# A change to a kernel

A Trainium2 kernel in raw Bass. Each change is traced through the code before it is run; then its result is given, and at the end why.

## The inputs

The reference program's inputs, by name, type and shape:

~~~text
dense_ctx: float32 [1024, 16]
ids: int32 [1024, 39]
tbl_0: float32 [1250, 16]
tbl_1: float32 [12500, 16]
tbl_2: float32 [125000, 16]
tbl_3: float32 [1000, 16]
tbl_4: float32 [125000, 16]
tbl_5: float32 [1250, 16]
tbl_6: float32 [125000, 16]
tbl_7: float32 [1250, 16]
tbl_8: float32 [125000, 16]
tbl_9: float32 [1000, 16]
tbl_10: float32 [125000, 16]
tbl_11: float32 [1250, 16]
tbl_12: float32 [125000, 16]
tbl_13: float32 [125000, 16]
tbl_14: float32 [1250, 16]
tbl_15: float32 [1250, 16]
tbl_16: float32 [125000, 16]
tbl_17: float32 [1000, 16]
tbl_18: float32 [125000, 16]
tbl_19: float32 [1000, 16]
tbl_20: float32 [12500, 16]
tbl_21: float32 [1000, 16]
tbl_22: float32 [1000, 16]
tbl_23: float32 [125000, 16]
tbl_24: float32 [1250, 16]
tbl_25: float32 [125000, 16]
tbl_26: float32 [125000, 16]
tbl_27: float32 [12500, 16]
tbl_28: float32 [1250, 16]
tbl_29: float32 [1000, 16]
tbl_30: float32 [1250, 16]
tbl_31: float32 [125000, 16]
tbl_32: float32 [125000, 16]
tbl_33: float32 [1250, 16]
tbl_34: float32 [1250, 16]
tbl_35: float32 [1000, 16]
tbl_36: float32 [12500, 16]
tbl_37: float32 [12500, 16]
tbl_38: float32 [1250, 16]
W_top1: float32 [208, 512]
b_top1: float32 [512]
W_top2: float32 [512, 256]
b_top2: float32 [256]
W_top3: float32 [256, 1]
L0_rec_W0: float32 [1521, 128]
L0_rec_W1: float32 [2496, 128]
~~~

## The kernel

This version passes the check below. Parts that the changes do not touch are left out, as marked.

~~~python
from contextlib import ExitStack
import numpy as np
import concourse.bass as bass
from concourse import mybir
ALU = mybir.AluOpType
ACT = mybir.ActivationFunctionType
AX = mybir.AxisListType
F32 = mybir.dt.float32
F32R = mybir.dt.float32r
BF16 = mybir.dt.bfloat16
I32 = mybir.dt.int32
P = 128
BATCH, FIELDS, DIM, MAPS = 1024, 39, 16, 128
NEXT = MAPS // 2
DENSE, TOP1, TOP2 = 16, 512, 256
BLOCKS = BATCH // P
QUARTERS = 4
TILES = BLOCKS * QUARTERS
DT = DIM // QUARTERS
BANK = 512
COLS = DT * P
PAIR = 2
WIDE = PAIR * COLS
PAIRS = FIELDS * (FIELDS + 1) // 2
FULL0 = PAIRS // P
REST = PAIRS - FULL0 * P
REST_AT = (0, 32, 64)
ROWS_R = REST_AT[-1] + REST
CH0 = FULL0 + 1
OWN = FULL0 - 1
PART = DIM - DT
CH1 = -(-FIELDS // 2)
FPAD = 2 * CH1
HALF = CH1 - 1
QUARTER = P // 4
SPREADS = ((QUARTER, NEXT, 0), (0, QUARTER, 1), (P - QUARTER, QUARTER, 1))
LOW_AT = 64
KR = LOW_AT + FPAD
TILE_EVENTS = "FVR0F0V0FHTVFFF"
FIRST_EVENTS = "FFR0F0F0FKTWFFF"
FIRST_TILES = 2
TOWER_AT = {1: (12, "M"), 2: (13, "N")}
AHEAD = {"F": 0, "H": 0, "K": 0, "V": 0, "W": 0, "0": 1, "R": 1, "T": 2}
LAYER0, LAYER1, SPLIT1, WHOLE, TOWER = "0R", "FHKVW", "HKVW", "0HKVW", "MNY"
HEAD_EVENTS = [("T", 0), ("R", 0), ("0", 0), ("0", 0), ("0", 0), ("T", 1)] + [("-", None)] * 3
TAIL_EVENTS = [("-", None)] * 6 + [(k, BLOCKS - 1) for k in TOWER]
RING = 4
XRING = 2
XSEL = 2
SLOTS = 2
NSPLIT = 8
NLOW = 7
NPROD = 10
FILL_LEAD = 3
MULT_LEAD = 4
ACT_LEAD = 2
ROUND_LEAD = 3
LOW0_LEAD = 0
LOW_LEAD = 1
LOWP_LEAD = 2
LAG0 = 3
LAG1 = 2
SPREAD_LEAD = 6
STORE_LAG = 3
RELU_LAG = 3
SUM_LAG = RELU_LAG + 3
DIRECT_PARTS, DIRECT_LAST = [(1, 14), (1, 15)], (2, 14)
CUR_PARTS, CUR_LAST = [(3, 6), (3, 13)], (0, 6)
FIRST_FIELDS = 20
LAY_OUT_AT = (24, 34)
GATHER_AT = (30, 54)
GATHER_END = 30
FIELD_PARTS = ((0, FIRST_FIELDS), (FIRST_FIELDS, FIELDS))
def layer_of(kind):
    return "1" if kind in LAYER1 else "0" if kind in LAYER0 else kind
def with_tower(tiles):
    found = []
    for q, events in enumerate(tiles):
        kinds = list(events)
        if q in TOWER_AT:
            at, kind = TOWER_AT[q]
            kinds.insert(at, kind)
        found.append("".join(kinds))
    return found
def block_events():
    return with_tower([TILE_EVENTS] * QUARTERS)
def first_block():
    return with_tower([FIRST_EVENTS] * FIRST_TILES + [TILE_EVENTS] * (QUARTERS - FIRST_TILES))
def plan():
    events, done = [], {}
    def add(kind, at):
        if kind in AHEAD and at >= TILES:
            return
        if kind in TOWER and at < 0:
            kind = "-"
        layer = layer_of(kind)
        if kind in "HKR":
            events.append((kind, at, FULL0 if kind == "R" else HALF - 1))
            return
        n = done.get((layer, at), 0)
        done[layer, at] = n + 1
        events.append((kind, at, PAIR * n))
    for kind, tile in HEAD_EVENTS:
        add(kind, tile)
    for t in range(TILES):
        kinds = first_block()[t] if t < QUARTERS else block_events()[t % QUARTERS]
        for kind in kinds:
            if kind == "M" and t // QUARTERS > 0:
                add("M", t // QUARTERS - 1)
            else:
                add(kind, t // QUARTERS - 1 if kind in TOWER else t + AHEAD[kind])
    for kind, b in TAIL_EVENTS:
        add(kind, b)
    return events
# ... lines 115 to 132 left out
    sel = np.zeros((KR, CH0, P), np.float32)
# ... lines 134 to 147 left out
def build(nc, ids, tables, sel_in, fold_in, w0a_in, w0b_in, w1_in, dense_in, top1_in, b1_in, top2_in, b2_in,
          top3_in, eye_in, out):
    events = plan()
    n_ev = len(events)
    head = len(HEAD_EVENTS)
    per_block = sum(map(len, block_events()))
    block_at = [head + per_block * b for b in range(BLOCKS)]
    counted = {"fills": "T" + LAYER0 + TOWER, "slots": "T" + LAYER0 + TOWER, "copies": "T", "steps0": LAYER0,
               "splits": LAYER0 + SPLIT1, "whole": WHOLE, "splits0": LAYER0, "splits1": SPLIT1, "steps1": LAYER1,
               "native": "FHK", "rounds": SPLIT1, "low_v": "0RKW", "low_p": "HV"}
    upto = {}
    for name, kinds in counted.items():
        n, upto[name] = 0, []
        for kind, _, _ in events:
# ... lines 162 to 165 left out
    split_chunks = sorted({c for kind, _, c in events if kind in "VW"})
    def through(name, e, i):
        return upto[name][e] + i * a_block[name]
    first, last, split_of = {}, {}, {}
    for e, (kind, tile, c) in enumerate(events):
        layer = layer_of(kind)
        first.setdefault((layer, tile), e)
        last[layer, tile] = e
        if kind in SPLIT1:
            split_of[tile] = e
    def opens(e):
        return first[layer_of(events[e][0]), events[e][1]] == e
    def closes(e):
        return last[layer_of(events[e][0]), events[e][1]] == e
    def prod(e):
        return (upto["steps1"][e] - 1) % NPROD
    def half(e):
        return (upto["splits"][e] - 1) % NSPLIT
    def lo(e):
        return (upto["whole"][e] - 1) % NLOW
    def slot_of(e):
        return slot[(upto["slots"][e] - 1) % SLOTS]
    def user_before(e, name, back):
        n = upto[name][e] - back
        return None if n < 1 else upto[name].index(n)
    with ExitStack() as ctx:
        def sb(name, shape, dt=F32):
            return ctx.enter_context(nc.sbuf_tensor(name, shape, dt))
        def sem(name):
            return ctx.enter_context(nc.semaphore(name))
# ... lines 196 to 198 left out
        rows_kept = sb("rows_kept", [P, DIM, FPAD])
        xrows = sb("xrows", [FPAD, XRING, COLS])
        xsel = sb("xsel", [KR, XSEL, COLS], F32R)
# ... lines 202 to 205 left out
        w0h = sb("w0h", [P, CH0, MAPS], F32R)
# ... lines 207 to 211 left out
        sel = sb("sel", [KR, CH0, P], F32R)
        fold = sb("fold", [P, CH0, FIELDS])
        eye = sb("eye", [P, P])
# ... lines 215 to 225 left out
        x_dram = nc.dram_tensor("x_dram", (RING, 2, CH1, COLS), F32, kind="Internal").ap()
# ... lines 227 to 230 left out
        psum = ctx.enter_context(nc.psum_tensor("psum", [P, 8, BANK], F32))
        slot = [psum[:, PAIR * s:PAIR * s + PAIR, :] for s in range(SLOTS)]
        acc = [psum[:, 4 + s, :] for s in range(2)]
        hid = psum[:, 6:8, :]
# ... lines 235 to 237 left out
        w1_loaded = sem("w1_loaded")
        sel_loaded = sem("sel_loaded")
        top_loaded = sem("top_loaded")
        gathered = [sem(f"gathered{n}") for n in range(2)]
        laid_out = [sem(f"laid_out{n}") for n in range(2)]
        setup_v = sem("setup_v")
        spread = [sem(f"spread{n}") for n in range(NPROD)]
        x_stored = [sem(f"x_stored{n}") for n in range(RING)]
# ... lines 246 to 248 left out
        sel_ready = sem("sel_ready")
        filled = sem("filled")
        copied = sem("copied")
        x_split = sem("x_split")
        high0_ready = sem("high0_ready")
        squared = sem("squared")
        multiplied = sem("multiplied")
# ... lines 256 to 258 left out
        split0_done = sem("split0_done")
# ... lines 260 to 274 left out
        def timeline(engine, slots_of):
            for e in range(-max(FILL_LEAD, SPREAD_LEAD), block_at[loop_from]):
                slots_of(e, 0)
            with engine.Fori(0, loop_to - loop_from) as i:
                for e in range(block_at[loop_from], block_at[loop_from + 1]):
                    slots_of(e, i)
            for e in range(block_at[loop_to], n_ev + SUM_LAG):
                slots_of(e, 0)
        def wait_low(engine, e, i):
            if events[e][0] in "HV":
                engine.wait_ge(low_p, through("low_p", e, i))
            else:
                engine.wait_ge(low_v, through("low_v", e, i))
        def wait_split(engine, e, i):
            if events[e][0] in LAYER0:
                engine.wait_ge(split0_done, through("splits0", e, i))
            else:
                engine.wait_ge(split1_done, through("splits1", e, i))
        def wait_read(engine, e, i):
            if events[e][0] == "F":
                engine.wait_ge(native_done, through("native", e, i))
            elif events[e][0] in "VW":
                wait_low(engine, e, i)
            else:
                wait_split(engine, e, i)
        def wait_halves(engine, e, i):
            was = user_before(e, "splits", NSPLIT)
            if was is not None:
                wait_split(engine, was, i)
        def kind_of(e):
            return events[e][0] if 0 <= e < n_ev else None
        def tile_slot(e):
            if e < head:
                return -1, -1, -1
            b, at = min((e - head) // per_block, BLOCKS), e - head
            at -= b * per_block
            for q, kinds in enumerate(block_events()):
                if at < len(kinds):
                    return b, q, at
                at -= len(kinds)
            return b, QUARTERS, at
# ... lines 316 to 319 left out
        def place_of(e):
            return (e - head) // per_block, (e - head) % per_block
        @block.sync
        def _(sp):
            def spread_x(e, i):
                _, tile, c = events[e]
                was = user_before(e, "steps1", NPROD)
                if was is not None:
                    wait_read(sp, was, i)
                if opens(e) and tile == 0:
                    sp.wait_ge(x_stored[0], 16)
                for at, n, h in SPREADS:
                    if at == P - QUARTER and closes(e) and tile + 1 < TILES:
                        sp.wait_ge(x_stored[(tile + 1) % RING], 16 * ((tile + 1) // RING + 1) + i * 16)
                    src = x_dram[tile % RING, h, c:c + PAIR, :]
                    sp.dma_start(products[at:at + n, prod(e), :].rearrange("p (n c) -> p n c", n=PAIR),
                                 src.partition_broadcast(n)).then_inc(spread[prod(e)], 16)
            def store_x(e, i):
                tile = events[e][1]
                sp.wait_ge(copied, through("copies", e, i))
                sp.dma_start(x_dram[tile % RING].rearrange("h n c -> (h n) c"),
                             xrows[:, tile % XRING, :]).then_inc(x_stored[tile % RING], 16)
            def load_dense(b, i):
                src = dense_in[b] if isinstance(i, int) else dense_in[bass.ds(b + i, 1)].rearrange("a d n -> (a d) n")
                sp.dma_start(feat_d[0:DENSE, :], src).then_inc(dense_loaded, 16)
            def slots_of(e, i):
                if kind_of(e - STORE_LAG) == "T":
                    store_x(e - STORE_LAG, i)
                if kind_of(e + SPREAD_LEAD) in tuple(LAYER1):
                    spread_x(e + SPREAD_LEAD, i)
                if kind_of(e - 1) == "M" and events[e - 1][1] + 1 < BLOCKS:
                    sp.wait_ge(filled, through("fills", e - 1, i))
                    load_dense(events[e - 1][1] + 1, i)
            sp.dma_start(ids_now[:], ids[0]).then_inc(ids_loaded, 16)
            sp.dma_start(stage_w0a, w0a_in).then_inc(w0_loaded, 16)
            sp.dma_start(stage_w0b, w0b_in).then_inc(w0_loaded, 16)
            sp.dma_start(fold[:], fold_in).then_inc(w0_loaded, 16)
            sp.dma_start(stage_sel, sel_in).then_inc(sel_loaded, 16)
            sp.dma_start(eye[:], eye_in).then_inc(sel_loaded, 16)
            sp.dma_start(w1[:].rearrange("p c m -> p (c m)"), w1_in).then_inc(w1_loaded, 16)
            sp.dma_start(ids_all[:], ids.rearrange("b p f -> p b f")).then_inc(all_loaded, 16)
            sp.dma_start(top1[:], top1_in).then_inc(top_loaded, 16)
            sp.dma_start(top2[:], top2_in).then_inc(top_loaded, 16)
            sp.dma_start(top3[:], top3_in).then_inc(top_loaded, 16)
            sp.dma_start(b1[:], b1_in).then_inc(top_loaded, 16)
            sp.dma_start(b2[:], b2_in).then_inc(top_loaded, 16)
            sp.wait_ge(setup_v, 1)
            load_dense(0, 0)
            timeline(sp, slots_of)
            sp.wait_ge(y_ready, BLOCKS + 1)
            sp.dma_start(out, y_row[:, P:]).then_inc(stored, 16)
            sp.wait_ge(stored, 16)
        @block.gpsimd
        def _(pool):
            def gather(f):
                pool.indirect_dma_start(rows[:, f * DIM:(f + 1) * DIM], None, tables[f],
                                        bass.IndirectOffsetOnAxis(ap=ids_now[:, f:f + 1],
                                                                  axis=0)).then_inc(gathered[f >= FIRST_FIELDS], 16)
            def low1(e, i):
                was = user_before(e, "whole", NLOW)
                if was is not None:
                    wait_split(pool, was, i)
                pool.wait_ge(rounded, through("rounds", e, i))
                pool.tensor_tensor(zl[:, lo(e), :], products[:, prod(e), :], zh[:, half(e), :].bitcast(F32),
                                   ALU.subtract).then_inc(low_p, 1)
            def low_last(e, i):
                was = user_before(e, "whole", NLOW)
                if was is not None:
                    wait_split(pool, was, i)
                pool.wait_ge(rounded, through("rounds", e, i))
                pool.tensor_tensor(zl[:, lo(e), 0:COLS], products[:, prod(e), COLS:WIDE],
                                   zh[:, half(e), 0:COLS].bitcast(F32), ALU.subtract).then_inc(low_p, 1)
            def free_slots(b, lo, hi):
                return [at for at in range(lo, hi) if kind_of(block_at[b] + at + LOWP_LEAD) not in ("H", "V")]
            def gathers_at(b, at):
                late = free_slots(1, GATHER_AT[0], per_block)
                early = free_slots(min(b, 1), 0, GATHER_END)
                before = 0 if b == 0 else len(late)
                if at in late and b + 2 < BLOCKS:
                    n, of = late.index(at), len(late) + len(free_slots(1, 0, GATHER_END))
                elif at in early and b + 1 < BLOCKS:
                    n, of = before + early.index(at), before + len(early)
                else:
                    return ()
                return range(FIELDS * n // of, FIELDS * (n + 1) // of)
            def slots_of(e, i):
                b, at = place_of(e)
                for part in range(2):
                    if e >= head and at == GATHER_AT[part] and b + 2 < BLOCKS:
                        pool.wait_ge(laid_out[part], b + 2 + i)
                if kind_of(e + LOWP_LEAD) == "H":
                    low_last(e + LOWP_LEAD, i)
                if kind_of(e + LOWP_LEAD) == "V":
                    low1(e + LOWP_LEAD, i)
                if e < head or b >= BLOCKS:
                    return
                for f in gathers_at(b, at):
                    gather(f)
            pool.wait_ge(ids_loaded, 16)
            for f in range(FIELDS):
                gather(f)
            pool.wait_ge(laid_out[0], 1)
            pool.wait_ge(laid_out[1], 1)
            timeline(pool, slots_of)
        @block.vector
        def _(dve):
            rows_df = rows[:].rearrange("p (f d) -> p d f", d=DIM)
            def lay_out(b, part, i):
                lo, hi = FIELD_PARTS[part]
                dve.wait_ge(gathered[part], 16 * (hi - lo) * (b + 1) + i * (16 * (hi - lo)))
                if b > 0:
                    dve.wait_ge(filled, through("fills", first["T", QUARTERS * b - 1], i))
                if b + 1 < BLOCKS:
                    at = (b + 1) * FIELDS + lo + i * FIELDS
                    flat = ids_all[:].rearrange("p b f -> p (b f)")
                    dve.tensor_copy(ids_now[:, lo:hi], flat[:, at:at + hi - lo] if isinstance(i, int) else
                                    flat[:, bass.ds(at, hi - lo)])
                if lo <= HALF < hi:
                    dve.tensor_copy(rows_kept[:, :, FIELDS:FPAD], rows_df[:, :, HALF:HALF + 1])
                dve.tensor_copy(rows_kept[:, :, lo:hi], rows_df[:, :, lo:hi]).then_inc(laid_out[part], 1)
            def split_x(e, i):
                tile = events[e][1]
                dve.wait_ge(copied, through("copies", e, i))
                dve.tensor_tensor(xsel[LOW_AT:KR, tile % XSEL, :], slot_of(e)[0:FPAD, 0, :],
                                  xsel[0:FPAD, tile % XSEL, :].bitcast(F32), ALU.subtract).then_inc(x_split, 1)
            def multiply(e, i):
                _, tile, _ = events[e]
                if opens(e):
                    dve.wait_ge(hid_ready, tile + 1 + i * QUARTERS)
                uses = sum(k in LAYER1 and prod(x) == prod(e) for x, (k, _, _) in enumerate(events[:e + 1]))
                dve.wait_ge(spread[prod(e)], 48 * uses + i * (48 * a_block["steps1"] // NPROD))
                to = products[:, prod(e), :].rearrange("p (a b) -> p a b", a=PAIR)
                dve.tensor_tensor(to, to, hid[:, tile % 2:tile % 2 + 1, :].to_broadcast([P, PAIR, COLS]),
                                  ALU.mult).then_inc(multiplied, 1)
            def low0(e, i):
                was = user_before(e, "whole", NLOW)
                if was is not None:
                    wait_split(dve, was, i)
                dve.wait_ge(squared, through("steps0", e, i))
                dve.tensor_tensor(zl[:, lo(e), :], slot_of(e).rearrange("p a b -> p (a b)"),
                                  zh[:, half(e), :].bitcast(F32), ALU.subtract).then_inc(low_v, 1)
# ... lines 461 to 465 left out
            def low1(e, i):
                was = user_before(e, "whole", NLOW)
                if was is not None:
                    wait_split(dve, was, i)
                dve.wait_ge(rounded, through("rounds", e, i))
                dve.tensor_tensor(zl[:, lo(e), :], products[:, prod(e), :], zh[:, half(e), :].bitcast(F32),
                                  ALU.subtract).then_inc(low_v, 1)
            def low_last(e, i):
                was = user_before(e, "whole", NLOW)
                if was is not None:
                    wait_split(dve, was, i)
                dve.wait_ge(rounded, through("rounds", e, i))
                dve.tensor_tensor(zl[:, lo(e), 0:COLS], products[:, prod(e), COLS:WIDE],
                                  zh[:, half(e), 0:COLS].bitcast(F32), ALU.subtract).then_inc(low_v, 1)
# ... lines 480 to 484 left out
            def sum_last(which, feat, lo, b, i, ready, part, feats):
                dve.wait_ge(ready, QUARTERS * (b + 1) + i * QUARTERS)
                dve.wait_ge(part, 2 * (b + 1) + i * 2)
                if b > 0:
                    dve.wait_ge(filled, through("fills", first["M", b - 1], i))
                dve.tensor_reduce(feat[lo:P, :], maps[lo:P, which, PART:].rearrange("p d b -> p b d"), AX.X,
                                  ALU.add).then_inc(feats, 1)
            def slots_of(e, i):
                b, at = place_of(e)
                if kind_of(e + LOW_LEAD) == "R":
                    low_rest(e + LOW_LEAD, i)
                if kind_of(e + LOW_LEAD) == "K":
                    low_last(e + LOW_LEAD, i)
                if kind_of(e + LOW_LEAD) == "W":
                    low1(e + LOW_LEAD, i)
                if kind_of(e + MULT_LEAD) in tuple(LAYER1):
                    multiply(e + MULT_LEAD, i)
                if kind_of(e + LOW0_LEAD) == "0":
                    low0(e + LOW0_LEAD, i)
                if kind_of(e + LOW_LEAD) == "T":
                    split_x(e + LOW_LEAD, i)
                if e >= head and at in LAY_OUT_AT and b + 1 < BLOCKS:
                    lay_out(b + 1, LAY_OUT_AT.index(at), i)
                sums(e, i)
            def sums(e, i):
                b, q, at = tile_slot(e)
                if (q, at) in DIRECT_PARTS:
                    sum_part(0, NEXT, DIRECT_PARTS.index((q, at)), b, i, direct_ready, direct_part)
                if (q, at) == DIRECT_LAST:
                    sum_last(0, feat_d, NEXT, b, i, direct_ready, direct_part, direct_feats)
                if (q, at) in CUR_PARTS:
                    sum_part(1, 0, CUR_PARTS.index((q, at)), b, i, cur_ready, cur_part)
                if (q, at) == CUR_LAST and b > 0:
                    sum_last(1, feat_c, 0, b - 1, i, cur_ready, cur_part, cur_feats)
            dve.memset(act2[:], 0.0).then_inc(top2_act, 1)
            dve.memset(xsel[:].bitcast(F32), 0.0)
            dve.memset(w1x[NEXT:P, 1, :].bitcast(F32), 0.0)
            dve.memset(feat_d[0:NEXT, :], 0.0).then_inc(setup_v, 1)
            w0h_flat = w0h[:].rearrange("p c m -> p (c m)")
            w0l_flat = w0l[:].rearrange("p c m -> p (c m)")
            rest_l = slice(REST_AT[1], REST_AT[1] + REST)
            dve.wait_ge(w0_loaded, 48)
            dve.tensor_tensor(stage_w0a, stage_w0a, stage_w0b, ALU.add).then_inc(setup_v, 1)
            dve.wait_ge(setup_v, 2)
            dve.tensor_scalar(stage_w0a, stage_w0a, 0.5, None, ALU.mult).then_inc(setup_v, 1)
            dve.wait_ge(sel_loaded, 32)
            dve.tensor_copy(sel[:].rearrange("p s m -> p (s m)"), stage_sel).then_inc(sel_ready, 1)
            dve.wait_ge(folded, 1)
            dve.tensor_copy(stage_own, acc[0][0:FIELDS, 0:MAPS]).then_inc(setup_v, 1)
            dve.wait_ge(setup_v, 4)
            dve.tensor_copy(w0h_flat, stage_w0a).then_inc(setup_v, 1)
# ... lines 536 to 538 left out
            for n, c in enumerate(split_chunks):
                dve.tensor_copy(w1h[:, n], w1[:, c:c + PAIR, :]).then_inc(setup_v, 1)
            dve.wait_ge(setup_v, 6 + len(split_chunks))
            for n, c in enumerate(split_chunks):
                dve.tensor_tensor(w1l[:, n], w1[:, c:c + PAIR, :], w1h[:, n].bitcast(F32), ALU.subtract)
            dve.tensor_tensor(w1x[NEXT:P, 0, :], w1[NEXT:P, HALF, :], w1x[NEXT:P, 0, :].bitcast(F32), ALU.subtract)
            dve.tensor_tensor(w0l_flat, stage_w0a, w0h_flat.bitcast(F32), ALU.subtract).then_inc(setup_v, 1)
            dve.wait_ge(setup_v, 7 + len(split_chunks))
            dve.tensor_copy(w0h[rest_l, FULL0, :], w0l[rest_l, FULL0, :].bitcast(F32)).then_inc(w_ready, 1)
            dve.wait_ge(all_loaded, 16)
            lay_out(0, 0, 0)
            lay_out(0, 1, 0)
            timeline(dve, slots_of)
        @block.scalar
        def _(act):
            def copy_out(e, i):
                tile = events[e][1]
                act.wait_ge(filled, through("fills", e, i))
                if tile >= XSEL:
                    act.wait_ge(filled, through("fills", last["0", tile - XSEL], i))
                act.copy(xsel[0:FPAD, tile % XSEL, :], slot_of(e)[0:FPAD, 0, :])
                if tile >= XRING:
                    n = (tile - XRING) // RING + 1
                    act.wait_ge(x_stored[(tile - XRING) % RING], 16 * n + i * 16)
                act.copy(xrows[:, tile % XRING, :], slot_of(e)[0:FPAD, 0, :]).then_inc(copied, 1)
            def square(e, i):
                act.wait_ge(filled, through("fills", e, i))
                wait_halves(act, e, i)
                r, n = (ROWS_R, 1) if events[e][0] == "R" else (P, PAIR)
                src = slot_of(e)[0:r, 0:n, :].rearrange("p a b -> p (a b)")
                act.activation(zh[0:r, half(e), 0:n * COLS], src, ACT.Square).then_inc(high0_ready, 1)
                act.activation(src, src, ACT.Square).then_inc(squared, 1)
            def round_high(e, i):
                act.wait_ge(multiplied, through("steps1", e, i))
                wait_halves(act, e, i)
                act.copy(zh[:, half(e), :], products[:, prod(e), :]).then_inc(rounded, 1)
            def round_last(e, i):
                act.wait_ge(multiplied, through("steps1", e, i))
                wait_halves(act, e, i)
                act.copy(zh[:, half(e), 0:COLS], products[:, prod(e), COLS:WIDE]).then_inc(rounded, 1)
# ... lines 579 to 598 left out
            def tower(e, i):
                kind, b, _ = events[e]
                act.wait_ge(filled, through("fills", e, i))
                if kind == "M":
                    for m in range(TOP1 // P):
                        ins = act.activation(act1[:, m, :], slot_of(e)[:, 0, m * P:(m + 1) * P], ACT.Relu,
                                             bias=b1[:, m:m + 1])
                    ins.then_inc(top1_act, 1)
                    copy_y(e, b - 1, i)
                if kind == "N":
                    for m in range(TOP2 // P):
                        ins = act.activation(act2[:, m, :], slot_of(e)[:, 0, m * P:(m + 1) * P], ACT.Relu,
                                             bias=b2[:, m:m + 1])
                    ins.then_inc(top2_act, 1)
                if kind == "Y":
                    copy_y(e, b, i)
            def slots_of(e, i):
                for tile in range(TILES):
                    if last["0", tile] + RELU_LAG == e:
                        relu0(tile, i)
                if kind_of(e + ACT_LEAD) in ("M", "N", "Y"):
                    tower(e + ACT_LEAD, i)
                if kind_of(e + ACT_LEAD) in tuple(LAYER0):
                    square(e + ACT_LEAD, i)
                if kind_of(e + ACT_LEAD) == "T":
                    copy_out(e + ACT_LEAD, i)
                if kind_of(e + ROUND_LEAD) in ("H", "K"):
                    round_last(e + ROUND_LEAD, i)
                if kind_of(e + ROUND_LEAD) in ("V", "W"):
                    round_high(e + ROUND_LEAD, i)
                for tile in range(TILES):
                    if last["1", tile] + 1 == e:
                        relu1(tile, i)
# ... lines 632 to 637 left out
        def _(pe):
# ... lines 639 to 644 left out
            def fill(e, i):
                kind, tile, c = events[e]
                was = user_before(e, "slots", SLOTS)
                if was is not None:
                    of, b = events[was][:2]
                    if of == "T":
                        pe.wait_ge(x_split, through("copies", was, i))
                    elif of in LAYER0:
                        wait_low(pe, was, i)
                    elif of == "M":
                        pe.wait_ge(y_ready, b + 1 + i)
# ... lines 656 to 658 left out
                if kind == "Y":
                    third_layer(e, tile, i).then_inc(filled, 1)
                    return
                if kind == "M":
# ... lines 663 to 666 left out
                    for m in range(TOP1 // P):
                        for q, f in enumerate((feat_c, feat_d)):
                            ins = pe.matmul(to[:, 0, m * P:(m + 1) * P], top1[:, q, m * P:(m + 1) * P], f[:],
                                            start=(q == 0), stop=(q == 1))
                    ins.then_inc(filled, 1)
                    return
                if kind == "N":
                    pe.wait_ge(top1_act, tile + 1 + i)
                    for m in range(TOP2 // P):
                        for q in range(TOP1 // P):
                            ins = pe.matmul(to[:, 0, m * P:(m + 1) * P], top2[:, q, m * P:(m + 1) * P], act1[:, q, :],
                                            start=(q == 0), stop=(q == TOP1 // P - 1))
                    ins.then_inc(filled, 1)
                    return
                if kind == "T":
                    pe.wait_ge(laid_out[0], tile // QUARTERS + 1 + i)
                    pe.wait_ge(laid_out[1], tile // QUARTERS + 1 + i)
                    flat = rows_kept[:].rearrange("p d f -> p (d f)")
                    for d in range(DT):
                        at, n = (tile % QUARTERS * DT + d) * FPAD, 2 * FPAD if d == 0 else FPAD
                        ins = pe.transpose(to[0:n, 0, d * P:(d + 1) * P], flat[:, at:at + n], eye[:])
                    ins.then_inc(filled, 1)
                    return
                if opens(e):
                    pe.wait_ge(x_split, through("copies", first["T", tile], i))
                for n in range(1 if kind == "R" else PAIR):
                    r = ROWS_R if kind == "R" else P
                    ins = pe.matmul(to[0:r, n, :], sel[:, c + n, 0:r], xsel[:, tile % XSEL, :],
                                    start=True, stop=True)
                ins.then_inc(filled, 1)
            def wait_acc(e, i):
                kind, tile, _ = events[e]
                if opens(e) and kind in LAYER0 and tile >= 2:
                    pe.wait_ge(cur_ready, tile - 1 + i * QUARTERS)
                if opens(e) and kind in LAYER1:
                    pe.wait_ge(direct_ready, tile + 1 + i * QUARTERS)
            def native(e, i):
                kind, tile, c = events[e]
                wait_acc(e, i)
                pe.wait_ge(multiplied, through("steps1", e, i))
                chunks = range(PAIR if kind == "F" else 1)
                for n in chunks:
                    ins = pe.matmul(acc[tile % 2], w1[:, c + n, :], products[:, prod(e), n * COLS:(n + 1) * COLS],
                                    start=(opens(e) and n == 0), stop=(closes(e) and n == chunks[-1]))
                ins.then_inc(native_done, 1)
            def high0(e, i):
                _, tile, c = events[e]
                pe.wait_ge(high0_ready, through("steps0", e, i))
                for n in range(PAIR):
                    for w in (w0h, w0l):
                        pe.matmul(acc[tile % 2], w[:, c + n, :], zh[:, half(e), n * COLS:(n + 1) * COLS],
                                  start=False, stop=False)
            def low0(e, i):
                _, tile, c = events[e]
                wait_low(pe, e, i)
                for n in range(PAIR):
                    ins = pe.matmul(acc[tile % 2], w0h[:, c + n, :], zl[:, lo(e), n * COLS:(n + 1) * COLS],
                                    start=False, stop=(closes(e) and n == PAIR - 1))
                ins.then_inc(split0_done, 1)
            def rest0(e, i):
                _, tile, c = events[e]
                wait_acc(e, i)
                wait_low(pe, e, i)
                pe.matmul(acc[tile % 2], w0h[0:ROWS_R, c, :], zh[0:ROWS_R, half(e), 0:COLS],
                          start=True, stop=False).then_inc(split0_done, 1)
            def last1(e, i):
                tile = events[e][1]
                wait_low(pe, e, i)
                pe.matmul(acc[tile % 2], w1x[:, 0, :], zh[:, half(e), 0:COLS], start=False, stop=False)
                pe.matmul(acc[tile % 2], w1x[:, 1, :], zl[:, lo(e), 0:COLS], start=False,
                          stop=False).then_inc(split1_done, 1)
            def high1(e, i):
                _, tile, c = events[e]
                pe.wait_ge(rounded, through("rounds", e, i))
                for n in range(PAIR):
                    for w in (w1h, w1l):
                        pe.matmul(acc[tile % 2], w[:, split_chunks.index(c), n, :],
                                  zh[:, half(e), n * COLS:(n + 1) * COLS], start=False, stop=False)
            def low1(e, i):
                _, tile, c = events[e]
                wait_low(pe, e, i)
                for n in range(PAIR):
                    ins = pe.matmul(acc[tile % 2], w1h[:, split_chunks.index(c), n, :],
                                    zl[:, lo(e), n * COLS:(n + 1) * COLS], start=False, stop=False)
                ins.then_inc(split1_done, 1)
            def slots_of(e, i):
                if kind_of(e - LAG0) == "0":
                    low0(e - LAG0, i)
                if kind_of(e) == "R":
                    rest0(e, i)
                if kind_of(e - LAG1) in ("H", "K"):
                    last1(e - LAG1, i)
                if kind_of(e - LAG1) in ("V", "W"):
                    low1(e - LAG1, i)
                if kind_of(e) in ("F", "H", "K"):
                    native(e, i)
                if kind_of(e) == "0":
                    high0(e, i)
                if kind_of(e) in ("V", "W"):
                    high1(e, i)
                if kind_of(e + FILL_LEAD) in tuple("T" + LAYER0 + TOWER):
                    fill(e + FILL_LEAD, i)
            pe.wait_ge(setup_v, 3)
            for c in range(CH0):
                ins = pe.matmul(acc[0][0:FIELDS, 0:MAPS], fold[:, c, :], stage_w0a[:, c * MAPS:(c + 1) * MAPS],
                                start=(c == 0), stop=(c == CH0 - 1))
            ins.then_inc(folded, 1)
            pe.wait_ge(sel_ready, 1)
            pe.wait_ge(w_ready, 1)
            pe.wait_ge(top_loaded, 5 * 16)
            timeline(pe, slots_of)
def kernel(**inputs):
# ... lines 779 to 782 left out
    def given(name, a):
        a = np.ascontiguousarray(a)
        arrays[name] = a
        return nc.dram_tensor(name, a.shape, mybir.dt.from_np(a.dtype), kind="ExternalInput").ap()
    def rows_of(w, index):
        w = np.concatenate([w, np.zeros((1, w.shape[1]), w.dtype)])
        return w[index].reshape(index.shape[0], -1)
# ... lines 790 to 801 left out
    args = [
# ... lines 803 to 816 left out
        nc.dram_tensor("y_dram", (1, BATCH), F32, kind="ExternalOutput").ap(),
# ... lines 818 to 822 left out
~~~

## The check

Each version is built for the chip and then run in the instruction-level simulator with its race detector on. The run must end, and the outputs must be finite and agree with the reference within bounds. A version can fail by a data race, a semaphore race, a deadlock, NaN or inf, wrong values, a read of memory that it has not written, or a refusal by the build. The simulator fills memory that was never written with NaN and refuses most reads of bytes that still belong to an earlier tile.

## Change 1, to the kernel above

~~~diff
--- before.py
+++ after.py
@@ -37,12 +37,14 @@
 LOW_AT = 64
 KR = LOW_AT + FPAD
 TILE_EVENTS = "FVR0F0V0FHTVFFF"
-FIRST_EVENTS = "FFR0F0F0FKTWFFF"
-FIRST_TILES = 2
+FIRST_EVENTS = ("FFR0F-F-FKTWFFF", "FFR0F0F0FKTWFFF")
 TOWER_AT = {1: (12, "M"), 2: (13, "N")}
 AHEAD = {"F": 0, "H": 0, "K": 0, "V": 0, "W": 0, "0": 1, "R": 1, "T": 2}
+TRANSPOSED = "TPQ"
 LAYER0, LAYER1, SPLIT1, WHOLE, TOWER = "0R", "FHKVW", "HKVW", "0HKVW", "MNY"
-HEAD_EVENTS = [("T", 0), ("R", 0), ("0", 0), ("0", 0), ("0", 0), ("T", 1)] + [("-", None)] * 3
+HEAD_EVENTS = [("Q", 0), ("0", 0), ("P", 1), ("0", 1)] + [("-", None)] * 5 + [
+    ("P", 0), ("0", 0), ("P", 1), ("0", 1)] + [("-", None)] * 5 + [
+    ("T", 0), ("R", 0), ("0", 0), ("T", 1)] + [("-", None)] * 3
 TAIL_EVENTS = [("-", None)] * 6 + [(k, BLOCKS - 1) for k in TOWER]
 RING = 4
 XRING = 2
@@ -66,13 +68,14 @@
 SUM_LAG = RELU_LAG + 3
 DIRECT_PARTS, DIRECT_LAST = [(1, 14), (1, 15)], (2, 14)
 CUR_PARTS, CUR_LAST = [(3, 6), (3, 13)], (0, 6)
-FIRST_FIELDS = 20
-LAY_OUT_AT = (24, 34)
-GATHER_AT = (30, 54)
+FIELD_PARTS = ((0, 24), (24, 33), (33, FIELDS))
+LAY_OUT_AT = {27: (0,), 33: (1, 2)}
+HEAD_LAY_OUT_AT = {5: (1,), 14: (2,)}
+GATHER_AT = {30: 0, 54: 2}
 GATHER_END = 30
-FIELD_PARTS = ((0, FIRST_FIELDS), (FIRST_FIELDS, FIELDS))
+AWAKE_AT = {5: (14, 4), 14: (6, 0)}
 def layer_of(kind):
-    return "1" if kind in LAYER1 else "0" if kind in LAYER0 else kind
+    return "1" if kind in LAYER1 else "0" if kind in LAYER0 else "P" if kind == "Q" else kind
 def with_tower(tiles):
     found = []
     for q, events in enumerate(tiles):
@@ -85,7 +88,7 @@
 def block_events():
     return with_tower([TILE_EVENTS] * QUARTERS)
 def first_block():
-    return with_tower([FIRST_EVENTS] * FIRST_TILES + [TILE_EVENTS] * (QUARTERS - FIRST_TILES))
+    return with_tower([*FIRST_EVENTS] + [TILE_EVENTS] * (QUARTERS - len(FIRST_EVENTS)))
 def plan():
     events, done = [], {}
     def add(kind, at):
@@ -108,7 +111,7 @@
             if kind == "M" and t // QUARTERS > 0:
                 add("M", t // QUARTERS - 1)
             else:
-                add(kind, t // QUARTERS - 1 if kind in TOWER else t + AHEAD[kind])
+                add(kind, t // QUARTERS - 1 if kind in TOWER else t + AHEAD.get(kind, 0))
     for kind, b in TAIL_EVENTS:
         add(kind, b)
     return events
@@ -152,7 +155,8 @@
     head = len(HEAD_EVENTS)
     per_block = sum(map(len, block_events()))
     block_at = [head + per_block * b for b in range(BLOCKS)]
-    counted = {"fills": "T" + LAYER0 + TOWER, "slots": "T" + LAYER0 + TOWER, "copies": "T", "steps0": LAYER0,
+    counted = {"fills": TRANSPOSED + LAYER0 + TOWER, "slots": TRANSPOSED + LAYER0 + TOWER, "copies": "TQ",
+               "selected": TRANSPOSED, "steps0": LAYER0,
                "splits": LAYER0 + SPLIT1, "whole": WHOLE, "splits0": LAYER0, "splits1": SPLIT1, "steps1": LAYER1,
                "native": "FHK", "rounds": SPLIT1, "low_v": "0RKW", "low_p": "HV"}
     upto = {}
@@ -166,13 +170,18 @@
     split_chunks = sorted({c for kind, _, c in events if kind in "VW"})
     def through(name, e, i):
         return upto[name][e] + i * a_block[name]
-    first, last, split_of = {}, {}, {}
+    first, last, split_of, rows_of, read_by = {}, {}, {}, {}, {}
     for e, (kind, tile, c) in enumerate(events):
         layer = layer_of(kind)
         first.setdefault((layer, tile), e)
         last[layer, tile] = e
         if kind in SPLIT1:
             split_of[tile] = e
+        if kind in TRANSPOSED:
+            rows_of[tile] = e
+        if kind in LAYER0:
+            rows_of[e, tile] = rows_of[tile]
+            read_by[rows_of[tile]] = e
     def opens(e):
         return first[layer_of(events[e][0]), events[e][1]] == e
     def closes(e):
@@ -183,6 +192,10 @@
         return (upto["splits"][e] - 1) % NSPLIT
     def lo(e):
         return (upto["whole"][e] - 1) % NLOW
+    def xbuf(e):
+        return (upto["selected"][e] - 1) % XSEL
+    def stores(tile):
+        return 16 * (tile // RING + 1 + (tile % RING == 0))
     def slot_of(e):
         return slot[(upto["slots"][e] - 1) % SLOTS]
     def user_before(e, name, back):
@@ -238,8 +251,8 @@
         w1_loaded = sem("w1_loaded")
         sel_loaded = sem("sel_loaded")
         top_loaded = sem("top_loaded")
-        gathered = [sem(f"gathered{n}") for n in range(2)]
-        laid_out = [sem(f"laid_out{n}") for n in range(2)]
+        gathered = [sem(f"gathered{n}") for n in range(len(FIELD_PARTS))]
+        laid_out = [sem(f"laid_out{n}") for n in range(len(FIELD_PARTS))]
         setup_v = sem("setup_v")
         spread = [sem(f"spread{n}") for n in range(NPROD)]
         x_stored = [sem(f"x_stored{n}") for n in range(RING)]
@@ -249,6 +262,7 @@
         sel_ready = sem("sel_ready")
         filled = sem("filled")
         copied = sem("copied")
+        x_ready = sem("x_ready")
         x_split = sem("x_split")
         high0_ready = sem("high0_ready")
         squared = sem("squared")
@@ -301,6 +315,8 @@
             was = user_before(e, "splits", NSPLIT)
             if was is not None:
                 wait_split(engine, was, i)
+        def part_of(f):
+            return next(n for n, (lo, hi) in enumerate(FIELD_PARTS) if lo <= f < hi)
         def kind_of(e):
             return events[e][0] if 0 <= e < n_ev else None
         def tile_slot(e):
@@ -328,22 +344,26 @@
                     wait_read(sp, was, i)
                 if opens(e) and tile == 0:
                     sp.wait_ge(x_stored[0], 16)
+                if c == 2 * PAIR and tile == 0:
+                    sp.wait_ge(x_stored[0], stores(0))
                 for at, n, h in SPREADS:
                     if at == P - QUARTER and closes(e) and tile + 1 < TILES:
-                        sp.wait_ge(x_stored[(tile + 1) % RING], 16 * ((tile + 1) // RING + 1) + i * 16)
+                        sp.wait_ge(x_stored[(tile + 1) % RING], stores(tile + 1) + i * 16)
                     src = x_dram[tile % RING, h, c:c + PAIR, :]
                     sp.dma_start(products[at:at + n, prod(e), :].rearrange("p (n c) -> p n c", n=PAIR),
                                  src.partition_broadcast(n)).then_inc(spread[prod(e)], 16)
             def store_x(e, i):
-                tile = events[e][1]
+                kind, tile, _ = events[e]
                 sp.wait_ge(copied, through("copies", e, i))
-                sp.dma_start(x_dram[tile % RING].rearrange("h n c -> (h n) c"),
-                             xrows[:, tile % XRING, :]).then_inc(x_stored[tile % RING], 16)
+                early = FIELD_PARTS[0][1]
+                lo, hi = (0, early) if kind == "Q" else (early if tile == 0 else 0, FPAD)
+                sp.dma_start(x_dram[tile % RING].rearrange("h n c -> (h n) c")[lo:hi],
+                             xrows[lo:hi, tile % XRING, :]).then_inc(x_stored[tile % RING], 16)
             def load_dense(b, i):
                 src = dense_in[b] if isinstance(i, int) else dense_in[bass.ds(b + i, 1)].rearrange("a d n -> (a d) n")
                 sp.dma_start(feat_d[0:DENSE, :], src).then_inc(dense_loaded, 16)
             def slots_of(e, i):
-                if kind_of(e - STORE_LAG) == "T":
+                if kind_of(e - STORE_LAG) in ("T", "Q"):
                     store_x(e - STORE_LAG, i)
                 if kind_of(e + SPREAD_LEAD) in tuple(LAYER1):
                     spread_x(e + SPREAD_LEAD, i)
@@ -374,7 +394,7 @@
             def gather(f):
                 pool.indirect_dma_start(rows[:, f * DIM:(f + 1) * DIM], None, tables[f],
                                         bass.IndirectOffsetOnAxis(ap=ids_now[:, f:f + 1],
-                                                                  axis=0)).then_inc(gathered[f >= FIRST_FIELDS], 16)
+                                                                  axis=0)).then_inc(gathered[part_of(f)], 16)
             def low1(e, i):
                 was = user_before(e, "whole", NLOW)
                 if was is not None:
@@ -392,7 +412,7 @@
             def free_slots(b, lo, hi):
                 return [at for at in range(lo, hi) if kind_of(block_at[b] + at + LOWP_LEAD) not in ("H", "V")]
             def gathers_at(b, at):
-                late = free_slots(1, GATHER_AT[0], per_block)
+                late = free_slots(1, min(GATHER_AT), per_block)
                 early = free_slots(min(b, 1), 0, GATHER_END)
                 before = 0 if b == 0 else len(late)
                 if at in late and b + 2 < BLOCKS:
@@ -404,9 +424,8 @@
                 return range(FIELDS * n // of, FIELDS * (n + 1) // of)
             def slots_of(e, i):
                 b, at = place_of(e)
-                for part in range(2):
-                    if e >= head and at == GATHER_AT[part] and b + 2 < BLOCKS:
-                        pool.wait_ge(laid_out[part], b + 2 + i)
+                if e >= head and at in GATHER_AT and b + 2 < BLOCKS:
+                    pool.wait_ge(laid_out[GATHER_AT[at]], b + 2 + i)
                 if kind_of(e + LOWP_LEAD) == "H":
                     low_last(e + LOWP_LEAD, i)
                 if kind_of(e + LOWP_LEAD) == "V":
@@ -414,19 +433,22 @@
                 if e < head or b >= BLOCKS:
                     return
                 for f in gathers_at(b, at):
+                    if b == 0 and f == FIELD_PARTS[1][0] and at < min(GATHER_AT):
+                        pool.wait_ge(laid_out[2], 1)
                     gather(f)
             pool.wait_ge(ids_loaded, 16)
             for f in range(FIELDS):
                 gather(f)
             pool.wait_ge(laid_out[0], 1)
-            pool.wait_ge(laid_out[1], 1)
             timeline(pool, slots_of)
         @block.vector
         def _(dve):
             rows_df = rows[:].rearrange("p (f d) -> p d f", d=DIM)
-            def lay_out(b, part, i):
-                lo, hi = FIELD_PARTS[part]
-                dve.wait_ge(gathered[part], 16 * (hi - lo) * (b + 1) + i * (16 * (hi - lo)))
+            def lay_out(b, parts, i):
+                lo, hi = FIELD_PARTS[parts[0]][0], FIELD_PARTS[parts[-1]][1]
+                for part in parts:
+                    n = 16 * (FIELD_PARTS[part][1] - FIELD_PARTS[part][0])
+                    dve.wait_ge(gathered[part], n * (b + 1) + i * n)
                 if b > 0:
                     dve.wait_ge(filled, through("fills", first["T", QUARTERS * b - 1], i))
                 if b + 1 < BLOCKS:
@@ -436,12 +458,11 @@
                                     flat[:, bass.ds(at, hi - lo)])
                 if lo <= HALF < hi:
                     dve.tensor_copy(rows_kept[:, :, FIELDS:FPAD], rows_df[:, :, HALF:HALF + 1])
-                dve.tensor_copy(rows_kept[:, :, lo:hi], rows_df[:, :, lo:hi]).then_inc(laid_out[part], 1)
+                dve.tensor_copy(rows_kept[:, :, lo:hi], rows_df[:, :, lo:hi]).then_inc(laid_out[parts[-1]], 1)
             def split_x(e, i):
-                tile = events[e][1]
-                dve.wait_ge(copied, through("copies", e, i))
-                dve.tensor_tensor(xsel[LOW_AT:KR, tile % XSEL, :], slot_of(e)[0:FPAD, 0, :],
-                                  xsel[0:FPAD, tile % XSEL, :].bitcast(F32), ALU.subtract).then_inc(x_split, 1)
+                dve.wait_ge(x_ready, through("selected", e, i))
+                dve.tensor_tensor(xsel[LOW_AT:KR, xbuf(e), :], slot_of(e)[0:FPAD, 0, :],
+                                  xsel[0:FPAD, xbuf(e), :].bitcast(F32), ALU.subtract).then_inc(x_split, 1)
             def multiply(e, i):
                 _, tile, _ = events[e]
                 if opens(e):
@@ -501,10 +522,12 @@
                     multiply(e + MULT_LEAD, i)
                 if kind_of(e + LOW0_LEAD) == "0":
                     low0(e + LOW0_LEAD, i)
-                if kind_of(e + LOW_LEAD) == "T":
+                if kind_of(e + LOW_LEAD) in tuple(TRANSPOSED):
                     split_x(e + LOW_LEAD, i)
                 if e >= head and at in LAY_OUT_AT and b + 1 < BLOCKS:
-                    lay_out(b + 1, LAY_OUT_AT.index(at), i)
+                    lay_out(b + 1, LAY_OUT_AT[at], i)
+                if e in HEAD_LAY_OUT_AT:
+                    lay_out(0, HEAD_LAY_OUT_AT[e], i)
                 sums(e, i)
             def sums(e, i):
                 b, q, at = tile_slot(e)
@@ -518,6 +541,7 @@
                     sum_last(1, feat_c, 0, b - 1, i, cur_ready, cur_part, cur_feats)
             dve.memset(act2[:], 0.0).then_inc(top2_act, 1)
             dve.memset(xsel[:].bitcast(F32), 0.0)
+            dve.memset(rows_kept[:], 0.0)
             dve.memset(w1x[NEXT:P, 1, :].bitcast(F32), 0.0)
             dve.memset(feat_d[0:NEXT, :], 0.0).then_inc(setup_v, 1)
             w0h_flat = w0h[:].rearrange("p c m -> p (c m)")
@@ -546,20 +570,23 @@
             dve.wait_ge(setup_v, 7 + len(split_chunks))
             dve.tensor_copy(w0h[rest_l, FULL0, :], w0l[rest_l, FULL0, :].bitcast(F32)).then_inc(w_ready, 1)
             dve.wait_ge(all_loaded, 16)
-            lay_out(0, 0, 0)
-            lay_out(0, 1, 0)
+            lay_out(0, (0,), 0)
             timeline(dve, slots_of)
         @block.scalar
         def _(act):
             def copy_out(e, i):
-                tile = events[e][1]
+                kind, tile, _ = events[e]
                 act.wait_ge(filled, through("fills", e, i))
-                if tile >= XSEL:
-                    act.wait_ge(filled, through("fills", last["0", tile - XSEL], i))
-                act.copy(xsel[0:FPAD, tile % XSEL, :], slot_of(e)[0:FPAD, 0, :])
+                was = user_before(e, "selected", XSEL)
+                if was is not None:
+                    act.wait_ge(filled, through("fills", read_by[was], i))
+                act.copy(xsel[0:FPAD, xbuf(e), :], slot_of(e)[0:FPAD, 0, :]).then_inc(x_ready, 1)
+                if kind == "P":
+                    return
+                if kind == "T" and tile == 0:
+                    act.wait_ge(x_stored[0], 16)
                 if tile >= XRING:
-                    n = (tile - XRING) // RING + 1
-                    act.wait_ge(x_stored[(tile - XRING) % RING], 16 * n + i * 16)
+                    act.wait_ge(x_stored[(tile - XRING) % RING], stores(tile - XRING) + i * 16)
                 act.copy(xrows[:, tile % XRING, :], slot_of(e)[0:FPAD, 0, :]).then_inc(copied, 1)
             def square(e, i):
                 act.wait_ge(filled, through("fills", e, i))
@@ -620,7 +647,7 @@
                     tower(e + ACT_LEAD, i)
                 if kind_of(e + ACT_LEAD) in tuple(LAYER0):
                     square(e + ACT_LEAD, i)
-                if kind_of(e + ACT_LEAD) == "T":
+                if kind_of(e + ACT_LEAD) in tuple(TRANSPOSED):
                     copy_out(e + ACT_LEAD, i)
                 if kind_of(e + ROUND_LEAD) in ("H", "K"):
                     round_last(e + ROUND_LEAD, i)
@@ -647,8 +674,10 @@
                 was = user_before(e, "slots", SLOTS)
                 if was is not None:
                     of, b = events[was][:2]
-                    if of == "T":
-                        pe.wait_ge(x_split, through("copies", was, i))
+                    if of in TRANSPOSED:
+                        pe.wait_ge(x_split, through("selected", was, i))
+                        if of != "P":
+                            pe.wait_ge(copied, through("copies", was, i))
                     elif of in LAYER0:
                         wait_low(pe, was, i)
                     elif of == "M":
@@ -678,22 +707,30 @@
                                             start=(q == 0), stop=(q == TOP1 // P - 1))
                     ins.then_inc(filled, 1)
                     return
-                if kind == "T":
-                    pe.wait_ge(laid_out[0], tile // QUARTERS + 1 + i)
-                    pe.wait_ge(laid_out[1], tile // QUARTERS + 1 + i)
+                if kind in TRANSPOSED:
+                    if kind == "T":
+                        pe.wait_ge(laid_out[0], tile // QUARTERS + 1 + i)
+                        pe.wait_ge(laid_out[2], tile // QUARTERS + 1 + i)
+                    else:
+                        pe.wait_ge(laid_out[c // PAIR], 1)
                     flat = rows_kept[:].rearrange("p d f -> p (d f)")
                     for d in range(DT):
                         at, n = (tile % QUARTERS * DT + d) * FPAD, 2 * FPAD if d == 0 else FPAD
                         ins = pe.transpose(to[0:n, 0, d * P:(d + 1) * P], flat[:, at:at + n], eye[:])
                     ins.then_inc(filled, 1)
                     return
-                if opens(e):
-                    pe.wait_ge(x_split, through("copies", first["T", tile], i))
+                if rows_of[e, tile] not in [rows_of.get((x, tile)) for x in range(e)]:
+                    pe.wait_ge(x_split, through("selected", rows_of[e, tile], i))
                 for n in range(1 if kind == "R" else PAIR):
                     r = ROWS_R if kind == "R" else P
-                    ins = pe.matmul(to[0:r, n, :], sel[:, c + n, 0:r], xsel[:, tile % XSEL, :],
+                    ins = pe.matmul(to[0:r, n, :], sel[:, c + n, 0:r], xsel[:, xbuf(rows_of[e, tile]), :],
                                     start=True, stop=True)
                 ins.then_inc(filled, 1)
+            def stay_awake(times, fields):
+                if fields:
+                    pe.wait_ge(gathered[1], 16 * fields)
+                for _ in range(times):
+                    pe.matmul(hid[:, 0, 0:P], eye[:], eye[:], start=True, stop=True)
             def wait_acc(e, i):
                 kind, tile, _ = events[e]
                 if opens(e) and kind in LAYER0 and tile >= 2:
@@ -715,7 +752,7 @@
                 for n in range(PAIR):
                     for w in (w0h, w0l):
                         pe.matmul(acc[tile % 2], w[:, c + n, :], zh[:, half(e), n * COLS:(n + 1) * COLS],
-                                  start=False, stop=False)
+                                  start=(opens(e) and n == 0 and w is w0h), stop=False)
             def low0(e, i):
                 _, tile, c = events[e]
                 wait_low(pe, e, i)
@@ -728,7 +765,7 @@
                 wait_acc(e, i)
                 wait_low(pe, e, i)
                 pe.matmul(acc[tile % 2], w0h[0:ROWS_R, c, :], zh[0:ROWS_R, half(e), 0:COLS],
-                          start=True, stop=False).then_inc(split0_done, 1)
+                          start=opens(e), stop=False).then_inc(split0_done, 1)
             def last1(e, i):
                 tile = events[e][1]
                 wait_low(pe, e, i)
@@ -764,7 +801,9 @@
                     high0(e, i)
                 if kind_of(e) in ("V", "W"):
                     high1(e, i)
-                if kind_of(e + FILL_LEAD) in tuple("T" + LAYER0 + TOWER):
+                if e in AWAKE_AT:
+                    stay_awake(*AWAKE_AT[e])
+                if kind_of(e + FILL_LEAD) in tuple(TRANSPOSED + LAYER0 + TOWER):
                     fill(e + FILL_LEAD, i)
             pe.wait_ge(setup_v, 3)
             for c in range(CH0):
~~~

### Trace

1. The hunks in order.
- Constants: new head with Q, P and T events; a shorter first tile; `FIELD_PARTS` in three; lay-out and gather slots; `AWAKE_AT`.
- `layer_of`, `first_block`, `plan`: Q shares P's count; `AHEAD.get`.
- `counted`: P and Q enter fills and slots; new count `selected`; `copies` is "TQ".
- `rows_of`, `read_by`, `xbuf`, `stores`: xsel buffers and x_stored totals.
- Semaphores: three `gathered`, three `laid_out`, new `x_ready`.
- SP: split store of tile 0 and a wait at c == 4.
- Pool: one start wait removed, one added before field 24.
- DVE: `lay_out` over several parts, memset of rows_kept, `split_x` on x_ready.
- ACT: `copy_out` with P returning early.
- PE: waits in `fill`, `stay_awake` into hid, `start` flags in acc.

2. Events by hand. Indices: 0 Q0, 1 "0" t0 c0, 2 P1 c0, 3 "0" t1 c0, 9 P0 c2, 10 "0" t0 c2, 11 P1 c2, 12 "0" t1 c2, 18 T0, 19 R0, 20 "0" t0 c4, 21 T1; head = 25. The first block tile "FFR0F-F-FKTWFFF" has 15 kinds and one "0" for tile 1, c4. Each tile keeps three pairs of chunks and one R, so no chunk is lost or doubled. `laid_out[c // PAIR]` gives part 0 for c = 0 and part 1 for c = 2.

3. Do the early chunks need unready fields? Chunks 0-1 hold 256 pairs and chunks 0-3 hold 512. With off-diagonal pairs ordered by larger field, 24 fields give 276 and 33 give 528, which suffices. The order is in pair_at and selections, left out, so it is not settled here. Fields not yet laid out are zeros by `dve.memset(rows_kept[:], 0.0)`, hence finite.

4. PSUM accumulation. Tile 0 opens at event 1: `start=(opens(e) and n == 0 and w is w0h)` is true once, over all 128 partitions and 512 columns. R at 19 has `start=opens(e)` false and adds. For tile 2 onward R comes first, opens, and high0 does not. acc[0] was read by DVE for `stage_own`; PE passes `w_ready` afterwards. Exactly one start per group.

5. xsel buffers. `selected` runs Q0 1, P1 2, P0 3, P1 4, T0 5, T1 6, so buffers are 0,1,0,1,0,1. P0 overwrites buffer 0 after `filled` through `read_by[0]` = event 1, the only fill that reads it. T0 waits for event 10, T2 for event 20. Four T per block keeps parity in the loop. DVE's read of the high half precedes x_split, which precedes the fill in `read_by`.

6. Slot release. For P, the only readers are ACT's first copy and `split_x`, which follows x_ready; x_split covers both. For Q and T the later xrows copy is covered by `pe.wait_ge(copied, ...)`. Copies count Q 1, T0 2, T1 3, the same as the increments, since P returns before `copied`.

7. Tile 0's store. Q stores rows 0-23, T0 rows 24-39. The spread of c = 0 reads rows 0,1,20,21; c = 2 reads 2,3,22,23; c = 4 reads 4,5,24,25 and waits for `stores(0)` = 32. SP stores T0 at slot 21 and spreads c = 4 (event 29) at slot 23, so no self-block. Can the wait for 16 mix two stores? T0's store follows `copied`, and ACT first does `act.wait_ge(x_stored[0], 16)`; the first store has landed. Tile 4 expects 48: Q, T0, tile 4. Tile 6's xrows reuse waits for stores(4) = 48.

8. rows_kept. DVE writes part 1 at slot 5 with no filled wait for b = 0. Transposes 0 and 2 read all 40 columns. DVE has already run `split_x` of event 2 at slot 1, which waits x_ready, which follows filled. Slot 14 likewise follows `split_x` of event 11 at slot 10. T0's fill waits laid_out[2].

9. Gathers. Block 0 has 30 free early slots; field 24 falls at n = 19, where `pool.wait_ge(laid_out[2], 1)` stands. Fields 0-23 need only laid_out[0]. In later blocks there are 23 late and 23 early slots; before slot 54 only fields below 39*18//46 = 15 are reached, all in part 0, and from slot 54 laid_out[2] is waited for. Field 38 is gathered by slot 29, before DVE's lay-out at 33. T of tile 4 fills at slot 38, after it. No cycle.

10. Deadlock in the head. Fill 1 (slot -2) needs `split_x(0)` at DVE slot -1, which needs ACT slot -2 only. Fill 3 (slot 0) needs low0(1) and `split_x(2)`, both DVE slot 1, needing ACT slots -1 and 0. DVE's multiply of event 25 at slot 21 needs relu0(0) at ACT slot 23 and PE low0(20) at slot 23; DVE's low0(20) was at slot 20, and T1's split at slot 20. It moves. relu0 is left out.

11. `stay_awake`. The operands are eye, loaded before `sel_ready`; the output is bank 6. relu0 writes hid later; its wait is unseen, but its input is PE's later accumulation. The other printed access to bank 6 in the head, DVE's `multiply`, waits for `hid_ready`.

12. Its wait: `pe.wait_ge(gathered[1], 16 * fields)` is 64 while nine gathers add 144 in total. The Trainium skill's DMA page says gathers in flight on one semaphore can fill a partial count between them. Does anything depend on which landed? PE reads only eye there; the rows are consumed after DVE's full 144. So no data hangs on it. Whether the detector objects to the ambiguous count itself is not shown by any printed line; all gathers come from one issuing queue. The suspicion stays open as a semaphore race, without any effect on values.

13. Loop counts: per block 22 slots, 32 splits, 28 whole, 4 selected; these divide by 2, 8, 7, 2. a_block's lines are left out.

14. Weighing. No wrong value, unwritten read or cycle was found. The riskiest new access is tile 0's two-part x_dram store, closed by `sp.wait_ge(x_stored[0], stores(0))` and ACT's wait for 16. The remaining doubt is the partial gathered[1] count, a possible semaphore race. The forecast is a pass, with C as the alternative.

Verdict before the run: it passes the check (chance of passing: 64 in 100).

### Result

The version failed with a data race.

~~~text
PsumBankConflict: PSUM bank conflict (core 0): DVE READ(psum) and the earlier Activation READ(psum) both use PSUM bank 0, partitions 0-31, and nothing orders them: the earlier instruction is Activation instruction #3 and engine DVE is only synchronized with Activation instructions through #2.
Prior Instruction I-2382 : ACT TensorCopy out=[dt.float32@xrows_set:[[1024, 40], [1, 512]]] in=[dt.float32@psum_set:[[4096, 40], [1, 512]]]  update:S[copied]++1
Current Instruction I-1605 : DVE TensorTensor wait:S[x_ready]>=1 out=[dt.float32r@xsel_set+65536:[[1024, 40], [1, 512]]] in=[dt.float32@psum_set:[[4096, 40], [1, 512]], dt.float32@xsel_set:[[1024, 40], [1, 512]]] op=AluOpType.subtract  update:S[x_split]++1
~~~

## Trying a fix

`split_x` of event 0 (I-1605) reads bank 0 while ACT's copy into `xrows` (I-2382) may still read it. `copy_out` now increments `x_ready` on its first copy, ACT #2; the second, #3, increments `copied`. The new line `dve.wait_ge(x_ready, ...)` orders only #2, and the new `pe.wait_ge(copied, ...)` guards only slot reuse. DVE needs `copied` for every Q and T. P has no second copy, so its wait stays. Waiting in `split_x` leaves ACT's order alone.

A separate slip stands in `AWAKE_AT`: 64 of part 1's 144 increments are awaited, while fields 28 to 32 are ordered neither after that wait nor after the counted increments. Nine fields, 24 to 32, make the count whole.

~~~diff
--- before.py
+++ after.py
@@ -74,5 +74,5 @@
 GATHER_AT = {30: 0, 54: 2}
 GATHER_END = 30
-AWAKE_AT = {5: (14, 4), 14: (6, 0)}
+AWAKE_AT = {5: (14, 9), 14: (6, 0)}
 def layer_of(kind):
     return "1" if kind in LAYER1 else "0" if kind in LAYER0 else "P" if kind == "Q" else kind
@@ -462,4 +462,6 @@
             def split_x(e, i):
                 dve.wait_ge(x_ready, through("selected", e, i))
+                if events[e][0] != "P":
+                    dve.wait_ge(copied, through("copies", e, i))
                 dve.tensor_tensor(xsel[LOW_AT:KR, xbuf(e), :], slot_of(e)[0:FPAD, 0, :],
                                   xsel[0:FPAD, xbuf(e), :].bitcast(F32), ALU.subtract).then_inc(x_split, 1)
~~~

Each Q or T subtraction now follows both ACT reads. Copies count Q 1, T0 2, T1 3, matching the increments. T0's copy waits for `x_stored[0]` at 16, which SP supplies at slot 3, so DVE at slot 17 cannot close a cycle. PE's wait for 144 precedes the fill of event 9, whose `laid_out[1]` needs those gathers anyway. The remaining risk is a fault hidden behind the first, chiefly the left-out field order or relu lines. Chance of passing: 80 in 100.

The patched version passed the check.

The run confirms the patched version under the check; it was not run on a chip. `copied` in `split_x` cures the conflict and gives up DVE's subtract ahead of the `xrows` copy. "DVE needs `copied`" is too strong: ACT could await `x_split` before that copy. No run tested the `AWAKE_AT` edit alone, so whether the check needed it is unproven.

## Why change 1 failed

The rule is in the message and on the Trainium skill's PSUM page: two engines on one bank and 32-partition quadrant at once collide, two reads included, even ScalarE with VectorE. By that page a chip would be harmed if the reads overlap: error 1004 and mostly wrong data. Before the change `split_x` waited on `copied`, which the second copy increments, so both ACT reads came first.

The trace in hindsight. Step 6 has the gap; what it states holds. It saw that "the later xrows copy is covered by `pe.wait_ge(copied, ...)`", but that wait orders only PE's refill. It never set the `xrows` copy against `split_x`, though two readers of one bank and quadrant also need an order between themselves. The diff printed both the moved wait, from `copied` to `x_ready`, and the two copies, and the PSUM page gives the rule.

Step 12 left a possible semaphore race open. The point that decides it is that an uncounted DMA increment races when it is ordered neither after the wait nor after the counted DMA increments; one issuing queue does not order the gathers' completions. The patched version waits for the whole count; whether the checker would have refused the partial one was not run. Step 14 inherited the gap of step 6: it named tile 0's two-part store as the riskiest new access and the `gathered[1]` count as the remaining doubt.

To carry over. When a wait is moved to an earlier signal of the same producer, list the producer's instructions after that signal, up to the old one. Each that touches a PSUM bank and quadrant which the waiting engine accesses, even read against read, or SBUF bytes which either of the two writes, must be ordered against that access by something else.
